# A change to a kernel

A Trainium2 kernel in Tile for eight cores. Each change is traced through the code before it is run; then its result is given, and at the end why.

## The inputs

From the reference program:

~~~python
kernel_name = 'mk_decoder_postln_d1_seqx_r8_066f24'
~~~

The reference program's inputs, by name, type and shape, before any split over the cores:

~~~text
x: bfloat16 [4, 256, 256]
ctx_512: bfloat16 [4, 256, 64]
L0_attn_w_qkv: bfloat16 [768, 256]
L0_attn_b_qkv: bfloat16 [768]
L0_attn_w_out: bfloat16 [256, 256]
L0_attn_b_out: bfloat16 [256]
L0_xattn_W0: bfloat16 [8, 64, 32]
L0_xattn_a_self0: bfloat16 [8, 32]
L0_xattn_a_neigh0: bfloat16 [8, 32]
L0_xattn_b0: bfloat16 [8, 32]
L0_xattn_W1: bfloat16 [8, 256, 32]
L0_xattn_a_self1: bfloat16 [8, 32]
L0_xattn_a_neigh1: bfloat16 [8, 32]
L0_xattn_b1: bfloat16 [8, 32]
L0_ffn_gate_w: bfloat16 [16, 256]
L0_ffn_expert_gate_w: bfloat16 [16, 176, 256]
L0_ffn_expert_up_w: bfloat16 [16, 176, 256]
L0_ffn_expert_down_w: bfloat16 [16, 256, 176]
L0_ffn_shared_gate_w: bfloat16 [704, 256]
L0_ffn_shared_up_w: bfloat16 [704, 256]
L0_ffn_shared_down_w: bfloat16 [256, 704]
L0_ffn_shared_expert_gate_w: bfloat16 [1, 256]
~~~

## The kernel

This version passes the check below. Parts that the changes do not touch are left out, as marked.

~~~python
import numpy as np, ml_dtypes
from concourse import mybir, bass
from concourse.libnrt import PhysicalAddress, logical_to_physical_core_id, get_dma_mask_from_physical
BF = mybir.dt.bfloat16
F32 = mybir.dt.float32
ALU = mybir.AluOpType
ACT = mybir.ActivationFunctionType
AX = mybir.AxisListType
NEG = -1.0e30
def input_shard_spec():
    b = ("core_a", "core_b")
    c = ("core_a", "core_b", "hbm")
# ... lines 13 to 27 left out
def tables():
    bf = ml_dtypes.bfloat16
    ident = np.eye(128, dtype=np.float32)
    P = np.arange(128)
    dcol = 0.2 * ((P % 32)[:, None] == np.arange(8)[None]).astype(np.float32)
    ctab = np.concatenate([ident, dcol], 1).astype(np.float32).astype(bf)
    freq = 10000.0 ** (-(np.arange(16) // 2) / 8.0)
    cs = lambda pos: (np.cos(pos[:, None] * freq[None]), np.sin(pos[:, None] * freq[None]))
    (c0, s0), (c1, s1) = cs(P), cs(P + 128)
    dg = [((P % 32) == gg + 2 * (P // 32)).astype(np.float32)[:, None] for gg in range(2)]
    e8 = ((P % 32) == 8).astype(np.float32)[:, None]
    ctf = np.concatenate([c0, c1, s0, s1] + dg + [e8], 1).astype(np.float32)
    pt, pf = [], []
# ... lines 41 to 47 left out
    crow = np.concatenate([((P % 32) == gg + 2 * (P // 32)) for gg in range(2)] + [(P % 32) == 8])[None].astype(np.float32).astype(bf)
    return ctab, ctf, crow, np.stack(pt).astype(np.float32).astype(bf), np.stack(pf).astype(np.float32)
def kernel(tc, ins, outs):
    nc = tc.nc
    V, S, P, T, SP = nc.vector, nc.scalar, nc.gpsimd, nc.tensor, nc.sync
# ... lines 53 to 60 left out
    with tc.sbuf_pool(name="sb", bufs=1) as sb, tc.sbuf_pool(name="wk", bufs=3) as wk, \
            tc.psum_pool(name="pp", bufs=1) as pp:
        cnt = [0]
        def pt(bank, shape, dt=F32):
            cnt[0] += 1
            return pp.tile(list(shape), dt, name=f"p{cnt[0]}b{bank}", offset=2048 * bank)
        mine1 = sb.tile([128, 1760], BF, name="mine1")
        every1 = sb.tile([128, 8, 1760], BF, name="every1")
        mine2 = sb.tile([128, 896], BF, name="mine2")
        every2 = sb.tile([128, 8, 896], BF, name="every2")
# ... lines 71 to 74 left out
        psp = SP.partition_id()
        xb = sb.tile([128, 2, 256], BF, name="xb")
        SP.dma_start(out=xb[:], in_=g("x")[0].rearrange("(t p) d -> p t d", p=128))
        ctab = sb.tile([128, 136], BF, name="ctab")
        S.dma_start(out=ctab[:], in_=ctab_d[:, :])
        pexp = sb.tile([128, 1], F32, name="pexp")
        V.memset(pexp[:], -0.5)
        epst = sb.tile([128, 1], F32, name="epst")
        V.memset(epst[:], 1e-5)
        dum = sb.tile([128, 2], F32, name="dum")
        S.activation(out=dum[:, 0:1], in_=pexp[:], func=ACT.Exp)
        ctf = sb.tile([128, 67], F32, name="ctf")
# ... lines 87 to 93 stand in the diff
        ctxb = sb.tile([128, 2, 64], BF, name="ctxb")
        S.dma_start(out=ctxb[:], in_=g("ctx_512")[0].rearrange("(t p) d -> p t d", p=128))
        W0 = sb.tile([65, 8, 32], BF, name="W0")
        P.dma_start(out=W0[0:64], in_=g("L0_xattn_W0").rearrange("h f o -> f h o"))
        crow = sb.tile([1, 384], BF, name="crow")
        ab0 = sb.tile([64, 2, 256], BF, name="ab0")
        P.dma_start(out=ab0[:, 0, :], in_=g("L0_xattn_a_self0").rearrange("(t h) o -> t (h o)", t=1).to_broadcast([64, 256]))
        P.dma_start(out=ab0[:, 1, :], in_=g("L0_xattn_a_neigh0").rearrange("(t h) o -> t (h o)", t=1).to_broadcast([64, 256]))
        xo = sb.tile([128, 256], BF, name="xo")
        cxo = sb.tile([128, 64], BF, name="cxo")
# ... lines 104 to 109 stand in the diff
        rows = sb.tile([1, 4, 256], BF, name="rows")
        wg = sb.tile([110, 2, 4, 256], BF, name="wg")
        for i, (ne, ns) in enumerate((("L0_ffn_expert_gate_w", "L0_ffn_shared_gate_w"), ("L0_ffn_expert_up_w", "L0_ffn_shared_up_w"))):
            ev = g(ne).rearrange("e f h -> (e f) h")
            SP.dma_start(out=wg[:, i, 0:3, :], in_=ev[0:330, :].rearrange("(c p) h -> p c h", p=110))
            SP.dma_start(out=wg[0:22, i, 3, :], in_=ev[330:352, :])
            SP.dma_start(out=wg[22:110, i, 3, :], in_=g(ns)[:, :])
        dn = sb.tile([32, 8, 528], BF, name="dn")
        dv = g("L0_ffn_expert_down_w").rearrange("(r e) d f -> e d r f", e=2)
        for e in range(2):
            SP.dma_start(out=dn[:, :, e * 176:(e + 1) * 176], in_=dv[e])
        SP.dma_start(out=dn[:].rearrange("d (q j) f -> d q (j f)", j=2)[:, :, 352:528], in_=g("L0_ffn_shared_down_w").rearrange("d (q f) -> d q f", q=4))
        wout = sb.tile([128, 2, 256], BF, name="wout")
        SP.dma_start(out=wout[:], in_=g("L0_attn_w_out").rearrange("(t p) d -> p t d", p=128))
        SP.dma_start(out=rows[:, 1, :], in_=g("L0_attn_b_out").rearrange("(t f) -> t f", t=1))
        SP.dma_start(out=crow[:], in_=crow_d[:, :])
        SP.dma_start(out=W0[64:65], in_=g("L0_xattn_b0").rearrange("(t h) o -> t h o", t=1))
        SP.dma_start(out=rows[:, 3, :], in_=g("L0_xattn_b1").rearrange("(t h) o -> t (h o)", t=1))
        W1 = sb.tile([128, 2, 8, 32], BF, name="W1")
        for c in range(2):
            SP.dma_start(out=W1[:, c, :, :], in_=g("L0_xattn_W1")[:, c * 128:(c + 1) * 128, :].rearrange("h p o -> p h o"))
        ab1 = sb.tile([128, 2, 256], BF, name="ab1")
        SP.dma_start(out=ab1[:, 0, :], in_=g("L0_xattn_a_self1").rearrange("(t h) o -> t (h o)", t=1).to_broadcast([128, 256]))
        SP.dma_start(out=ab1[:, 1, :], in_=g("L0_xattn_a_neigh1").rearrange("(t h) o -> t (h o)", t=1).to_broadcast([128, 256]))
        gw = sb.tile([17, 256], BF, name="gw")
        SP.dma_start(out=gw[0:16, :], in_=g("L0_ffn_gate_w")[:, :])
        SP.dma_start(out=gw[16:17, :], in_=g("L0_ffn_shared_expert_gate_w")[:, :])
        ident = ctab[:, 0:128]
        dcol = ctab[:, 128:136]
        cosK = ctf[:, 0:32].rearrange("p (c j) -> p c j", c=2)
        sinK = ctf[:, 32:64].rearrange("p (c j) -> p c j", c=2)
        mask_q = ptab[:, 0:256]
        maskT0, maskT1 = ptab[:, 256:320], ptab[:, 320:384]
        def st(shape, dt, name):
            return sb.tile(shape, dt, name=name)
        ones = st([1, 256], BF, "ones")
        scr = st([128, 512], BF, "scr")
        permb = st([128, 128], BF, "permb")
        Ka = st([128, 2, 16, 32], BF, "Ka")
        Qa = st([128, 16, 32], BF, "Qa")
        Va = st([128, 2, 16, 17], BF, "Va")
        PT0 = st([128, 4, 2, 2, 128], BF, "PT0")
# ... lines 152 to 158 stand in the diff
        QT = [st([128, 2, 128], BF, f"QT{i}") for i in range(2)]
        QT2 = [st([128, 2, 128], BF, f"QT2{i}") for i in range(2)]
        kt = [st([128, 2, 16, 8, 2], F32, f"kt{i}") for i in range(2)]
        qt = [st([128, 16, 8, 2], F32, f"qt{i}") for i in range(2)]
        ctS = st([65, 2, 2, 64], BF, "ctS")
        cto = st([64, 128], BF, "cto")
        wst0 = st([64, 2, 8], BF, "wst0")
        wst1 = st([128, 2, 2, 8], BF, "wst1")
        pr0 = st([64, 2, 8, 32], F32, "pr0")
        pr1 = st([128, 2, 2, 8, 32], F32, "pr1")
        wtp = [st([(64, 128)[l], l + 1, 4, 32], BF, f"wtp{l}") for l in range(2)]
        wsp = [st([(64, 128)[l], l + 1, 2, 4, 32], BF, f"wsp{l}") for l in range(2)]
# ... lines 171 to 174 left out
        fl = [st([128, 2, 8, 32], BF, f"fl{l}") for l in range(2)]
        gwT = st([128, 2, 17], BF, "gwT")
        hid = [st([128, 880], BF, f"hid{q}") for q in range(4)]
        ctSf = ctS[:].rearrange("f p c r -> f (p c r)")
        Qaf = Qa[:].rearrange("p h j -> p (h j)")
        Qa4 = Qa[:].rearrange("p (t i) j -> p t i j", t=4)
        MM = dict(skip_group_check=True)
        with tc.collective(replica_groups=[list(range(8))], shared_outs=[every1[:], every2[:], pair[:], every[:]], sems=4) as cc, \
                tc.manual_schedule(engines={mybir.EngineType.PE, mybir.EngineType.DVE, mybir.EngineType.Activation, mybir.EngineType.Pool}):
            V.memset(scr[:], 0.25)
            V.memset(ones[:], 1.0)
            V.memset(every[:], 0.0)
            P.memset(Ka[:, :, :, 16:32], 0.0)
            P.memset(Ka[:, :, :, 16:17], 1.0)
            P.memset(Qa[:, :, 16:32], 0.0)
            P.memset(Va[:, :, :, 16:17], 1.0)
            def warm(n, bank, c=512):
# ... lines 192 to 241 stand in the diff
                    T.transpose(ps[:, c * 110:(c + 1) * 110], wg[:, i, c, k * 128:(k + 1) * 128], ident[0:110, 0:110])
                S.copy(out=mine1[:, (i * 2 + k) * 440:(i * 2 + k + 1) * 440], in_=ps[:])
            def prepL(l, bank):
                ps = pt(bank, (128, 2, 128))
                for gg in range(2):
                    T.matmul(ps[:, gg, :], lhsT=crow[:, gg * 128:(gg + 1) * 128], rhs=ones[:, 0:128], start=(gg == 0), stop=False, **MM)
                def go(rhs_k, k, defer=False):
                    ev = lambda: V.tensor_copy(out=Lt[l][:], in_=ps[:])
                    for gg in range(2):
                        T.matmul(ps[:, gg, :], lhsT=wsp[l][:, k, gg].rearrange("f i r -> f (i r)"), rhs=rhs_k, start=False, stop=(k == l), **MM)
                    if k == l:
                        if defer:
# ... lines 254 to 256 left out
            def prepR(l, bank):
                ps = pt(bank, (128, 256))
                T.matmul(ps[:], lhsT=crow[:, 256:384], rhs=ones[:], start=True, stop=False, **MM)
                def go(rhs_k, defer=False):
                    def ev():
                        V.tensor_copy(out=Rt[l][:], in_=ps[:])
                    for k in range(l + 1):
                        T.matmul(ps[:], lhsT=wtp[l][:, k].rearrange("f i r -> f (i r)"), rhs=rhs_k(k), start=False, stop=(k == l), **MM)
                    if defer:
                        return ev
                    ev()
                return go
            def upair(l, i, bank):
                ps = pt(bank, (128, 2, 256))
                for gg in range(2):
                    T.matmul(ps[:, gg, :], lhsT=Lt[l][32 * i:32 * i + 32, gg, :], rhs=Rt[l][32 * i:32 * i + 32, :], start=(gg == 0), stop=True, tile_position=(32 * i, 0), **MM)
                return ps
            def relu8(dst, ps):
                S.activation(out=dst, in_=ps[:], func=ACT.Relu, scale=0.8)
            def wstart(l, i, bank, ps=None):
                first = ps is None
                if first:
                    ps = pt(bank, (128, 2, 256))
                w0 = 32 * ((i + 1) % 4)
                for j in range(2):
                    T.matmul(ps[:, j, :], lhsT=dcol[w0:w0 + 32, 2 * i + j:2 * i + j + 1].to_broadcast([32, 128]), rhs=Rt[l][w0:w0 + 32, :], start=(first and j == 0), stop=not first, tile_position=(w0, 0), **MM)
                return ps
            def wadd(ps=None, bank=None):
                first = ps is None
                if first:
                    ps = pt(bank, (128, 2, 256))
                T.matmul(ps[:], lhsT=ident, rhs=Ab[:].unsqueeze(1).to_broadcast([128, 2, 256]), start=first, stop=not first, **MM)
# ... lines 289 to 307 stand in the diff
                sq[q] = ps = pt(bank, (128, 2, 2, 256))
# ... lines 309 to 330 stand in the diff
            S.copy(out=QT[1][:], in_=qtp[:, 2:4])
            with nc.allow_low_precision("attention vectors as bf16 matmul operands"):
                V.tensor_reduce(out=wst0[:], in_=pr0[:], axis=AX.X, op=ALU.add)
            P.tensor_copy(out=wtp[0][:, 0, :, 0:8], in_=wst0[:, 1, :].unsqueeze(1).to_broadcast([64, 4, 8]))
            P.tensor_copy(out=wsp[0][:, 0, :, :, 8], in_=wst0[:, 0, :].rearrange("f (i g) -> f g i", g=2))
            def scores(q):
                t0, i0 = q // 2, 2 * (q % 2)
                ps = sq[q]
                for tt in range(2):
                    for b in range(2):
                        r0 = 32 * (i0 + b)
# ... lines 342 to 355 stand in the diff
                c0 = ps[:, :, 0:256].rearrange("p b (t n) -> p b t n", t=2)
                c1 = ps[:, :, 256:384].rearrange("p b (t n) -> p b t n", t=2)
                for b in range(2):
                    T.matmul(c0[:, b, :, 0:64], lhsT=ident, rhs=maskT0.unsqueeze(1).to_broadcast([128, 2, 64]), start=True, stop=False, **MM)
                    T.matmul(c1[:, b], lhsT=ident, rhs=maskT1.unsqueeze(1).to_broadcast([128, 2, 64]), start=False, stop=False, **MM)
                for tt in range(2):
                    for b in range(2):
                        r0 = 32 * (i0 + b)
                        T.matmul(c0[:, b, tt, :], lhsT=KT[t0][r0:r0 + 32, tt, 0:128], rhs=QT2[t0][r0:r0 + 32, tt, :], start=False, stop=True, tile_position=(r0, 0), **MM)
                    for b in range(2):
                        r0 = 32 * (i0 + b)
                        T.matmul(c1[:, b, tt, :], lhsT=KT[t0][r0:r0 + 32, tt, 128:256], rhs=QT2[t0][r0:r0 + 32, tt, 64:128], start=False, stop=True, tile_position=(r0, 0), **MM)
                S.activation(out=PT0[:, q], in_=c0, func=ACT.Exp, scale=0.25)
                S.activation(out=PT1[:, q, :, :, 64:128], in_=c1, func=ACT.Exp, scale=0.25)
            def pvmm(q):
                t0, i0 = 2 * (q // 2), 2 * (q % 2)
                for b in range(2):
                    for tt in range(2):
                        h = 4 * (t0 + tt) + i0 + b
                        T.matmul(op[:, h, :], lhsT=PT0[:, q, b, tt, :], rhs=Va[:, 0, h, :], start=(h == 0), stop=False, **MM)
# ... lines 376 to 438 stand in the diff
            V.tensor_tensor(out=ob[:], in0=op[:, :, 0:16], in1=rd[:].unsqueeze(2).to_broadcast([128, 16, 16]), op=ALU.mult)
            ops_ = pt(0, (128, 2, 128), BF)
            obf = ob[:].rearrange("p h d -> p (h d)")
            for k in range(2):
                T.transpose(ops_[:, k, :], obf[:, k * 128:(k + 1) * 128], ident)
            f0p = pt(6, (128, 2, 256))
            for sl_ in range(2):
                T.matmul(f0p[:, sl_, :], lhsT=ctSf[:, sl_ * 128:(sl_ + 1) * 128], rhs=W0[:].rearrange("f h o -> f (h o)"), start=(sl_ == 0), stop=True, **MM)
            f0v = f0p[:].rearrange("p s (h o) -> p s h o", o=32)
            S.copy(out=fh[0][:, :, :, 0:32], in_=f0v)
            f0s = st([128, 2, 8, 32], F32, "f0s")
            S.copy(out=f0s[:], in_=f0v)
            rps = pt(3, (128, 2, 32), BF)
# ... lines 452 to 458 stand in the diff
            V.scalar_tensor_tensor(out=e0[:, 0, 1], in0=u0[0][:, 1], scalar=0.2, in1=r0_[:, 1], op0=ALU.mult, op1=ALU.add)
            for k in range(2):
# ... lines 461 to 470 stand in the diff
                if stt is None:
                    stt = st([128, 1, 6], F32, "st" + nm)
                    V.bn_stats(out=stt[:, 0, :], in_=src)
                V.bn_aggr(out=mv[:], in_=stt[:])
                rs = st([128, 1], F32, "rstd" + nm)
                ve = st([128, 1], F32, "ve" + nm)
                V.tensor_scalar(out=ve[:], in0=mv[:, 1:2], scalar1=1e-5, scalar2=None, op0=ALU.add)
                P.tensor_tensor(out=rs[:], in0=ve[:], in1=pexp[:], op=ALU.pow)
# ... lines 479 to 481 left out
            V.tensor_reduce(out=ymx[:], in_=y[:], axis=AX.X, op=ALU.max)
            yc = st([128, 256], F32, "yc")
            V.tensor_scalar(out=yc[:].rearrange("n (p c r) -> n c p r", p=2, c=2), in0=y[:].rearrange("n (c p r) -> n c p r", c=2, p=2),
                            scalar1=ymx[:, 0:1], scalar2=None, op0=ALU.subtract)
            Ab = st([128, 256], BF, "Ab")
            V.tensor_scalar(out=Ab[:], in0=yc[:], scalar1=rs1[:, 0:1], scalar2=1e10, op0=ALU.mult, op1=ALU.mult)
            nb1 = st([128, 1], F32, "nb1")
# ... lines 489 to 494 stand in the diff
            h1 = st([128, 256], F32, "h1")
            st2 = st([128, 2, 6], F32, "st2")
            class Gat:
                def __init__(self, l, zpair):
                    self.l, self.zpair, self.z, self.a = l, zpair, {}, {}
                    self.hp, self.ex = [None, None], {}
                    self.hb = ((5, 6), (7, 6))[l]
# ... lines 502 to 504 left out
                def B(self, i):
                    if i < 3:
                        ps = pt(self.zb[i % 2], (128, 2, 2, 128))
                        for j in range(2):
                            for s in range(2):
                                T.matmul(ps[:, j, s, :], lhsT=self.z[i][j][:, s * 128:(s + 1) * 128], rhs=ident, start=(j == 0 and s == 0), stop=True, **MM)
                        aT = wk.tile([128, 2, 2, 128], BF, name="aT", tag="aT")
# ... lines 512 to 515 left out
                    for j in range(2):
                        ps = pt((self.zb[1], self.zl)[j], (128, 2, 128))
                        for s in range(2):
                            T.matmul(ps[:, s, :], lhsT=self.z[i][j][:, s * 128:(s + 1) * 128], rhs=ident, start=(s == 0), stop=True, **MM)
                        aT = wk.tile([128, 2, 128], BF, name="aH", tag="aH")
# ... lines 521 to 531 left out
                def X(self, k):
                    cs = slice(k * 128, (k + 1) * 128)
                    ps = pt((7, 4)[k], (128, 128), BF)
                    T.transpose(ps[:], h0[:, cs], ident)
                    if k == 0:
                        S.copy(out=h0T[:, cs], in_=ps[:])
                    else:
                        V.tensor_copy(out=h0T[:, cs], in_=ps[:])
                def E1(self, k):
                    hp, l = self.hp[k], self.l
                    cs = slice(k * 128, (k + 1) * 128)
                    rd = wk.tile([128, 4], F32, name="rdt", tag="rdt")
                    V.reciprocal(out=rd[:], in_=hp[:, :, 32])
                    num, rdb = hp[:, :, 0:32], rd[:].unsqueeze(2).to_broadcast([128, 4, 32])
                    mn = wk.tile([128, 4, 32], F32, name="mn", tag="mn")
                    V.scalar_tensor_tensor(out=mn[:], in0=num, scalar=0.0, in1=rdb, op0=ALU.min, op1=ALU.mult)
                    ee = wk.tile([128, 4, 32], F32, name="ee", tag="ee")
                    S.activation(out=ee[:], in_=mn[:], func=ACT.Exp)
                    hx = wk.tile([128, 4, 32], F32, name="hx", tag="hx")
                    V.tensor_tensor(out=hx[:], in0=num, in1=rdb, op=ALU.mult)
                    if l == 1:
                        V.scalar_tensor_tensor(out=hx[:], in0=hx[:], scalar=0.0, in1=x1m[:, cs].rearrange("p (h o) -> p h o", o=32), op0=ALU.max, op1=ALU.add)
# ... lines 554 to 556 left out
                def E2(self, k):
                    cs = slice(k * 128, (k + 1) * 128)
                    ee, hx = self.ex[k]
                    if self.l == 0:
                        V.scalar_tensor_tensor(out=h0[:, cs].rearrange("p (h o) -> p h o", o=32), in0=ee[:], scalar=-1.0, in1=hx[:], op0=ALU.add, op1=ALU.max)
                    else:
                        V.tensor_tensor(out=h1[:, cs], in0=ee[:].rearrange("p h o -> p (h o)"), in1=hx[:].rearrange("p h o -> p (h o)"), op=ALU.add)
                def bn(self, k):
                    V.bn_stats(out=st2[:, k, :], in_=h1[:, k * 128:(k + 1) * 128])
            def zgen(i, src, act):
                if i == 3:
                    out_ = []
                    for j in range(2):
                        z = wk.tile([128, 256], BF, name="zh", tag="zh")
                        mx = wk.tile([128, 1], F32, name="mh", tag="mh")
                        a, b = src(j)
                        V.tensor_tensor_reduce(out=z[:], in0=a, in1=b, scale=1.0, scalar=-3e38, op0=ALU.add, op1=ALU.max, accum_out=mx[:])
                        zs = wk.tile([128, 256], BF, name="zsh", tag="zsh")
# ... lines 575 to 577 left out
                z = wk.tile([128, 2, 256], BF, name="z", tag="z")
                mx = wk.tile([128, 2], F32, name="mx", tag="mx")
                for j in range(2):
                    a, b = src(j)
                    V.tensor_tensor_reduce(out=z[:, j, :], in0=a, in1=b, scale=1.0, scalar=-3e38, op0=ALU.add, op1=ALU.max, accum_out=mx[:, j:j + 1])
                zs = wk.tile([128, 2, 256], BF, name="zs", tag="zs")
                if act:
                    nm = wk.tile([128, 1], F32, name="nm", tag="nm")
                    V.tensor_scalar(out=nm[:], in0=mx[:, 1:2], scalar1=-1.0, scalar2=None, op0=ALU.mult)
# ... lines 587 to 590 left out
            def zp0(i):
                return zgen(i, lambda j: (W0p[i][:, j, :], e0[:, i, j, :]) if i in W0p else (e0[:, i, j, :], Ab[:]), 1 if i in (1, 2) else 0)
            g0 = Gat(0, zp0)
            W1p = {}
            wadd(W0p[1])
            g0.A(0)
            g0.A(1)
            g0.B(0)
            wadd(W0p[2])
            g0.A(2)
            g0.B(1)
            wadd(W0p[3])
# ... lines 603 to 611 stand in the diff
            W1p[0] = wadd(bank=2)
            g0.E2(0)
            g0.X(0)
            pl1 = prepL(1, 1)
            g0.E1(1)
            pl1(h0T[:, 0:128], 0)
            warm(1, 0, 384)
            g0.E2(1)
            g0.X(1)
            pr1f = prepR(1, 5)
            for arm in tc.SwitchCoreId([mybir.EngineType.Pool]):
# ... lines 623 to 627 left out
                cc.remote_dma_fused([
                    bass.RemoteDMATransfer(dma_engine_mask=m_, srcs=[h0T[:]], dsts=[bass.Dst(pair[:, me % 2, :], rid=a_.rid, pnc=a_.pnc, write_sem=cc.sems[2].sem)], alu_op=bass.HOSTGEN_ALU_COPY)
                    for m_, a_ in ((pm, pa), (sm, paS))])
            pl1(h0T[:, 128:256], 1)
            W1f = lambda k: W1[:, k].rearrange("f h o -> f (h o)")
# ... lines 633 to 635 left out
            def R(i):
                rl[i] = wk.tile([128, 2, 256], F32, name="r", tag="r")
# ... lines 638 to 644 left out
            W1p[1] = wadd(bank=3)
            f1p = pt(6, (128, 2, 256))
            for s in range(2):
                T.matmul(f1p[:, s, :], lhsT=ones[:, 0:128], rhs=rows[:, 3, :], start=(s == 0), stop=False, **MM)
            warm(2, 4)
            cc.wait_inc(cc.sems[2], 16, acquire=[pair[:]])
            pr1f(lambda k: prv[:, :, k, :])
            warm(2, 7)
            def U(i):
                u1[i] = upair(1, i, i % 2)
            def W(i):
                if i not in W1p:
                    W1p[i] = wadd(bank=2 + i % 2)
                wstart(1, i, None, W1p[i])
# ... lines 659 to 661 left out
            R(0)
            U(1)
            W(1)
            R(1)
# ... lines 666 to 670 left out
            R(2)
            W(2)
            f1v = f1p[:].rearrange("p s (h o) -> p s h o", o=32)
            S.copy(out=fh[1][:, :, :, 0:32], in_=f1v)
            S.copy(out=f0s[:], in_=f1v)
            P.tensor_tensor(out=fl[1][:], in0=f0s[:], in1=fh[1][:, :, :, 0:32], op=ALU.subtract)
# ... lines 677 to 679 left out
            R(3)
# ... lines 681 to 704 left out
            P.tensor_scalar(out=rsh[:], in0=rs[:], scalar1=0.5, scalar2=None, op0=ALU.mult)
            x2 = st([128, 256], F32, "x2")
            P.tensor_scalar(out=x2[:], in0=h1[:], scalar1=mu, scalar2=rs[:, 0:1], op0=ALU.subtract, op1=ALU.mult)
            x2h = st([128, 256], BF, "x2h")
            P.tensor_copy(out=x2h[:], in_=x2[:])
            x2m = st([128, 256], BF, "x2m")
            P.tensor_tensor(out=x2m[:], in0=x2[:], in1=x2h[:], op=ALU.subtract)
            warm(5, 1)
            hT_ = []
            for n, (src, eng) in enumerate(((hch, S.copy), (hcl, V.tensor_copy))):
                xp = pt(n, (128, 2, 128), BF)
                for k in range(2):
                    T.transpose(xp[:, k, :], src[:, k * 128:(k + 1) * 128], ident)
                xt = st([128, 2, 128], BF, f"hcT{n}")
                eng(out=xt[:], in_=xp[:])
# ... lines 720 to 724 left out
            def G1(r, i, k):
                if k == 0:
                    gus[r, i] = pt(GB[r % 3][i], (128, 512))
                T.matmul(gus[r, i][:, 0:440], lhsT=x2T[:, k, :], rhs=every1[:, r, (i * 2 + k) * 440:(i * 2 + k + 1) * 440], start=(k == 0), stop=(k == 1))
# ... lines 729 to 732 left out
            def Gs(r):
                sls[r] = sl = wk.tile([128, 440], F32, name="sl", tag="sl", bufs=5)
                S.activation(out=sl[:], in_=gus[r, 0][:, 0:440], func=ACT.Silu, scale=rs[:, 0:1])
            def P1(r):
                sus[r] = su = wk.tile([128, 440], BF, name="su", tag="su")
                V.tensor_tensor(out=su[:], in0=gus[r, 1][:, 0:440], in1=sls[r][:], op=ALU.mult)
            def P2(r):
                for a, b, e, o in SEG(r):
                    V.tensor_scalar(out=hid[r // 2][:, o:o + b - a], in0=sus[r][:, a:b], scalar1=wm[:, e:e + 1], scalar2=None, op0=ALU.mult)
            ups = {}
            def Gc(r):
                ups[r] = up = wk.tile([128, 440], F32, name="up", tag="up")
                S.copy(out=up[:], in_=gus[r, 1][:, 0:440])
            def Gh(r):
                up = ups.get(r, gus[r, 1])
                for a, b, e, o in SEG(r):
                    V.scalar_tensor_tensor(out=hid[r // 2][:, o:o + b - a], in0=up[:, a:b], scalar=wm[:, e:e + 1], in1=sls[r][:, a:b], op0=ALU.mult, op1=ALU.mult)
            def Hh(r):
                hps = pt({4: 1, 6: 6, 7: 1}.get(r, 0), (128, 4, 128))
                q, j = divmod(r, 2)
                n = 3 + j
                for c in range(n):
                    o = OFF[3 * j + c]
                    T.matmul(hps[:, c, :], lhsT=hid[q][:, o:o + 128], rhs=permb[:], start=(c == 0), stop=True, **MM)
                hts[r] = hT = wk.tile([128, 4, 128], BF, name="hT", tag="hT")
                S.copy(out=hT[:, 0:n], in_=hps[:, 0:n])
            def D(r):
                q, j = divmod(r, 2)
                for c in range(3 + j):
                    n = 7 * q + 3 * j + c
                    T.matmul(y2[:], lhsT=hts[r][0:112 if c == 3 else 128, c, :], rhs=every2[0:112 if c == 3 else 128, :, n * 32:(n + 1) * 32], start=False, stop=(r == 7 and c == 3), **MM)
# ... lines 764 to 766 left out
            cc.wait_inc(cc.sems[0], 16, acquire=[every1[:]])
            cc.wait_inc(cc.sems[1], 16, acquire=[every2[:]])
# ... lines 769 to 792 left out
            V.tensor_scalar(out=den[:], in0=th[:, 1:17], scalar1=-1.0, scalar2=1.0, op0=ALU.mult, op1=ALU.add)
            V.reciprocal(out=den[:], in_=den[:])
            V.scalar_tensor_tensor(out=den[:], in0=th[:, 1:17], scalar=1.0, in1=den[:], op0=ALU.add, op1=ALU.mult)
            wm = st([128, 17], F32, "wm")
            ws = st([128, 1], F32, "ws")
            V.scalar_tensor_tensor(out=wm[:, 0:16], in0=rep[:], scalar=-2e38, in1=den[:], op0=ALU.is_le, op1=ALU.mult, accum_out=ws[:])
            V.tensor_scalar(out=wm[:, 16:17], in0=th[:, 0:1], scalar1=1.0, scalar2=rsh[:, 0:1], op0=ALU.add, op1=ALU.mult)
            V.reciprocal(out=ws[:], in_=ws[:])
            V.tensor_scalar(out=wm[:, 0:16], in0=wm[:, 0:16], scalar1=ws[:, 0:1], scalar2=rs[:, 0:1], op0=ALU.mult, op1=ALU.mult)
# ... lines 802 to 842 left out
            V.tensor_scalar(out=res[:], in0=y2[:], scalar1=mv[:, 0:1], scalar2=rs[:, 0:1], op0=ALU.subtract, op1=ALU.mult)
            for arm in tc.SwitchCoreId([mybir.EngineType.Pool]):
# ... lines 845 to 848 left out
                for c in range(2):
                    cc.remote_dma_fused([
                        bass.RemoteDMATransfer(dma_engine_mask=1 << ms[e], srcs=[res[16 * e + 8 * c:16 * e + 8 * c + 8, :]], dsts=[bass.Dst(every[base + 16 * c:base + 16 * c + 8, e, :], rid=pa.rid, pnc=pa.pnc, write_sem=cc.sems[3].sem)], alu_op=bass.HOSTGEN_ALU_COPY)
                        for e in range(8)])
                if me == 0:
                    cc.wait_inc(cc.sems[3], 128, acquire=[every[:]])
        SP.dma_start(out=out.rearrange("b (q e) d -> (b q) (e d)", e=8), in_=every[:].rearrange("q e d -> q (e d)"))
~~~

## The check

Each version is built for the chip and then run in the instruction-level simulator with its race detector on. The run must end, and the outputs must be finite and agree with the reference within bounds. A version can fail by a data race, a semaphore race, a deadlock, NaN or inf, wrong values, a read of memory that it has not written, or a refusal by the build. The simulator fills memory that was never written with NaN and refuses most reads of bytes that still belong to an earlier tile. Tile gives a tile its slot at its first write; tiles of one tag take their slots in the order in which the code first writes them, while other ready work may be reordered; a deadlock over slots is found when the kernel is built.

## Change 1, to the kernel above

~~~diff
--- before.py
+++ after.py
@@ -87,7 +87,7 @@
         S.dma_start(out=ctf[:], in_=ctf_d[:, :])
         wqkv = sb.tile([128, 6, 256], BF, name="wqkv")
         wq_v = g("L0_attn_w_qkv").rearrange("(t p) d -> p t d", p=128)
-        SP.dma_start(out=wqkv[:, 2:6, :], in_=wq_v[:, 2:6, :])
+        SP.dma_start(out=wqkv[:, 2:4, :], in_=wq_v[:, 2:4, :])
         bq = sb.tile([1, 768], BF, name="bq")
         S.dma_start(out=bq[:], in_=g("L0_attn_b_qkv").rearrange("(t f) -> t f", t=1))
         SP.dma_start(out=wqkv[:, 0:2, :], in_=wq_v[:, 0:2, :])
@@ -104,6 +104,7 @@
         SP.dma_start(out=xo[:], in_=g("x")[0].rearrange("(c p q) d -> p c q d", c=2, p=2)[bass.ds(psp % 2, 1)].rearrange("a c q d -> (a c) q d"))
         ptab = sb.tile([128, 384], BF, name="ptab")
         ptf = sb.tile([128, 2, 16], F32, name="ptf")
+        SP.dma_start(out=wqkv[:, 4:6, :], in_=wq_v[:, 4:6, :])
         SP.dma_start(out=ptf[:].rearrange("p t j -> p (t j)"), in_=ptf_d[bass.ds(psp % 2, 1), :, :].rearrange("a p f -> (a p) f"))
         SP.dma_start(out=ptab[:], in_=ptab_d[bass.ds(psp % 2, 1), :, :].rearrange("a p f -> (a p) f"))
         SP.dma_start(out=cxo[:], in_=g("ctx_512")[0].rearrange("(c p q) d -> p c q d", c=2, p=2)[bass.ds(psp % 2, 1)].rearrange("a c q d -> (a c) q d"))
@@ -152,7 +153,8 @@
         PT1 = st([128, 4, 2, 2, 128], BF, "PT1")
         xT = st([128, 2, 256], BF, "xT")
         xTo = st([128, 2, 2, 64], BF, "xTo")
-        wkvT = st([128, 2, 512], BF, "wkvT")
+        wkT = st([128, 2, 256], BF, "wkT")
+        wvT = st([128, 2, 256], BF, "wvT")
         wqT = st([128, 2, 256], BF, "wqT")
         woT = st([128, 2, 256], BF, "woT")
         KT = [st([128, 2, 256], BF, f"KT{i}") for i in range(2)]
@@ -192,50 +194,20 @@
                 ps = pt(bank, (128, 512))
                 for _ in range(n):
                     T.matmul(ps[:, 0:c], lhsT=scr[:, 0:128], rhs=scr[:, 0:c], start=True, stop=True, **MM)
-            warm(5, 7)
-            V.memset(ctS[64:65], 1.0)
+            warm(4, 7)
             xTp = pt(0, (128, 2, 256), BF)
             for k in range(2):
                 for t in range(2):
                     T.transpose(xTp[:, k, t * 128:(t + 1) * 128], xb[:, t, k * 128:(k + 1) * 128], ident)
             V.tensor_copy(out=xT[:], in_=xTp[:])
-            for k in range(2):
-                wps = pt(1 + k, (128, 512), BF)
-                for t in range(4):
-                    T.transpose(wps[:, t * 128:(t + 1) * 128], wqkv[:, 2 + t, k * 128:(k + 1) * 128], ident)
-                if k == 0:
-                    S.copy(out=wkvT[:, 0], in_=wps[:])
-                else:
-                    V.tensor_copy(out=wkvT[:, 1], in_=wps[:])
-            wqp = pt(3, (128, 2, 256), BF)
-            for k in range(2):
-                for t in range(2):
-                    T.transpose(wqp[:, k, t * 128:(t + 1) * 128], wqkv[:, t, k * 128:(k + 1) * 128], ident)
-            S.copy(out=wqT[:], in_=wqp[:])
-            cps = pt(4, (64, 256), BF)
-            for t in range(2):
-                T.transpose(cps[:, t * 128:(t + 1) * 128], ctxb[:, t, :], ident)
-            V.tensor_copy(out=ctS[0:64].rearrange("f p c r -> f c p r"), in_=cps[:].rearrange("f (c p r) -> f c p r", c=2, p=2))
-            kv = [pt(5 + c, (128, 512)) for c in range(2)]
-            xop = pt(7, (128, 2, 128), BF)
-            def vcopy(c):
-                S.copy(out=Va[:, c, :, 0:16], in_=kv[c][:, 256:512].rearrange("p (h d) -> p h d", d=16))
-            for c in range(2):
-                T.matmul(kv[c][:], lhsT=ones[:, 0:128], rhs=bq[:, 256:768], start=True, stop=False)
+            def wtr(t0, bank):
+                ps = pt(bank, (128, 2, 256), BF)
                 for k in range(2):
-                    T.matmul(kv[c][:], lhsT=xT[:, k, c * 128:(c + 1) * 128], rhs=wkvT[:, k, :], start=False, stop=(k == 1))
-                vcopy(c)
-                if c == 0:
-                    for k in range(2):
-                        T.transpose(xop[:, k, :], xo[:, k * 128:(k + 1) * 128], ident)
-                    S.copy(out=xTo[:].rearrange("p k c r -> p k (c r)"), in_=xop[:])
-            qp = pt(0, (128, 256))
-            T.matmul(qp[:], lhsT=ones[:, 0:128], rhs=bq[:, 0:256], start=True, stop=False)
-            for k in range(2):
-                T.matmul(qp[:], lhsT=xTo[:, k, :, :].rearrange("p c r -> p (c r)"), rhs=wqT[:, k, :], start=False, stop=(k == 1))
-            P.tensor_tensor(out=pr0[:], in0=W0[0:64].unsqueeze(1).to_broadcast([64, 2, 8, 32]), in1=ab0[:].rearrange("f t (h o) -> f t h o", o=32), op=ALU.mult)
-            P.memset(wtp[0][:], 0.0)
-            P.memset(wsp[0][:], 0.0)
+                    for t in range(2):
+                        T.transpose(ps[:, k, t * 128:(t + 1) * 128], wqkv[:, t0 + t, k * 128:(k + 1) * 128], ident)
+                return ps
+            V.tensor_copy(out=wkT[:], in_=wtr(2, 1)[:])
+            S.copy(out=wqT[:], in_=wtr(0, 3)[:])
             def ffw(i, k, bank):
                 ps = pt(bank, (128, 440), BF)
                 for c in range(4):
@@ -289,19 +261,39 @@
                 return ps
             def rope_mul(dst, src, tb):
                 V.tensor_tensor(out=dst.rearrange("p h d w -> p h (d w)"), in0=src.rearrange("p (h j) -> p h j", j=16), in1=tb.unsqueeze(1).to_broadcast([128, 16, 16]), op=ALU.mult)
-            def rope_add(eng, dst, a, b):
+            def rope_add(eng, dst, a, b, eng2=None):
                 eng.tensor_tensor(out=dst[:, :, 0:8], in0=a[:, :, :, 0], in1=b[:, :, :, 1], op=ALU.subtract)
-                eng.tensor_tensor(out=dst[:, :, 8:16], in0=b[:, :, :, 0], in1=a[:, :, :, 1], op=ALU.add)
-            rope_mul(kt[0][:, 0], kv[0][:, 0:256], cosK[:, 0, :])
-            rope_mul(kt[1][:, 0], kv[0][:, 0:256], sinK[:, 0, :])
-            rope_add(P, Ka[:, 0], kt[0][:, 0], kt[1][:, 0])
-            rope_mul(kt[0][:, 1], kv[1][:, 0:256], cosK[:, 1, :])
-            rope_mul(kt[1][:, 1], kv[1][:, 0:256], sinK[:, 1, :])
-            rope_add(P, Ka[:, 1], kt[0][:, 1], kt[1][:, 1])
+                (eng2 or eng).tensor_tensor(out=dst[:, :, 8:16], in0=b[:, :, :, 0], in1=a[:, :, :, 1], op=ALU.add)
+            def proj(bank, lhs, wT, col):
+                ps = pt(bank, (128, 256))
+                T.matmul(ps[:], lhsT=ones[:, 0:128], rhs=bq[:, col:col + 256], start=True, stop=False)
+                for k in range(2):
+                    T.matmul(ps[:], lhsT=lhs(k), rhs=wT[:, k, :], start=False, stop=(k == 1))
+                return ps
+            xc = lambda c: (lambda k: xT[:, k, c * 128:(c + 1) * 128])
+            for c in range(2):
+                kp = proj(5 + c, xc(c), wkT, 256)
+                rope_mul(kt[0][:, c], kp[:], cosK[:, c, :])
+                rope_mul(kt[1][:, c], kp[:], sinK[:, c, :])
+                if c == 0:
+                    rope_add(P, Ka[:, 0], kt[0][:, 0], kt[1][:, 0])
+            xop = pt(7, (128, 2, 128), BF)
+            for k in range(2):
+                T.transpose(xop[:, k, :], xo[:, k * 128:(k + 1) * 128], ident)
+            S.copy(out=xTo[:].rearrange("p k c r -> p k (c r)"), in_=xop[:])
+            qp = proj(0, lambda k: xTo[:, k, :, :].rearrange("p c r -> p (c r)"), wqT, 0)
             rope_mul(qt[0][:], qp[:], ptf[:, 0, :])
             rope_mul(qt[1][:], qp[:], ptf[:, 1, :])
+            rope_add(P, Ka[:, 1], kt[0][:, 1], kt[1][:, 1], V)
             rope_add(V, Qa[:], qt[0][:], qt[1][:])
+            S.copy(out=wvT[:], in_=wtr(4, 2)[:])
+            for c in range(2):
+                vp = proj((1, 3)[c], xc(c), wvT, 512)
+                S.copy(out=Va[:, c, :, 0:16], in_=vp[:].rearrange("p (h d) -> p h d", d=16))
+            P.tensor_tensor(out=pr0[:], in0=W0[0:64].unsqueeze(1).to_broadcast([64, 2, 8, 32]), in1=ab0[:].rearrange("f t (h o) -> f t h o", o=32), op=ALU.mult)
             P.memset(PT1[:, :, :, :, 0:64], 0.0)
+            P.memset(wtp[0][:], 0.0)
+            P.memset(wsp[0][:], 0.0)
             for l in range(2):
                 P.memset(fh[l][:, :, :, 32:33], 1.0)
             def masks(q, bank):
@@ -309,22 +301,17 @@
                 for b in range(2):
                     T.matmul(ps[:, b], lhsT=ident, rhs=mask_q.unsqueeze(1).to_broadcast([128, 2, 256]), start=True, stop=False, **MM)
             sq = {}
-            ffw(0, 0, 3)
-            warm(2, 7)
             ktp = pt(4, (128, 4, 256), BF)
             qtp = pt(5, (128, 4, 128), BF)
             def ktr(c):
                 for t in range(4):
                     T.transpose(ktp[:, t, c * 128:(c + 1) * 128], Ka[:, c].rearrange("p h j -> p (h j)")[:, t * 128:(t + 1) * 128], ident)
-            cop = pt(6, (64, 128), BF)
-            T.transpose(cop[:], cxo[:], ident)
-            S.copy(out=cto[:], in_=cop[:])
             ktr(0)
-            masks(0, 0)
             ktr(1)
             for t in range(4):
                 T.transpose(qtp[:, t, :], Qaf[:, t * 128:(t + 1) * 128], ident)
-            masks(1, 2)
+            masks(0, 0)
+            masks(1, 6)
             V.tensor_copy(out=KT[0][:], in_=ktp[:, 0:2])
             S.copy(out=QT[0][:], in_=qtp[:, 0:2])
             S.copy(out=KT[1][:], in_=ktp[:, 2:4])
@@ -342,14 +329,14 @@
                         T.matmul(ps[:, b, tt, :], lhsT=QT[t0][r0:r0 + 32, tt, :], rhs=KT[t0][r0:r0 + 32, tt, :], start=False, stop=True, tile_position=(r0, 0), **MM)
                 with nc.allow_low_precision("softmax max rounded to bf16"):
                     V.tensor_reduce(out=Qa4[:, 2 * t0:2 * t0 + 2, i0:i0 + 2, 16].rearrange("p t i -> p i t"), in_=ps[:], axis=AX.X, op=ALU.max, negate=True)
-            def requeue(t0, bank):
-                ps = pt(bank, (128, 2, 128), BF)
+            def requeue(q):
+                t0, i0 = q // 2, 2 * (q % 2)
+                ps = pt(2, (128, 2, 128), BF)
+                r = slice(32 * i0, 32 * i0 + 64)
                 for t in range(2):
-                    T.transpose(ps[:, t, :], Qaf[:, (2 * t0 + t) * 128:(2 * t0 + t + 1) * 128], ident)
-                if t0 == 0:
-                    S.copy(out=QT2[t0][:], in_=ps[:])
-                else:
-                    V.tensor_copy(out=QT2[t0][:], in_=ps[:])
+                    c0 = (2 * t0 + t) * 128 + 32 * i0
+                    T.transpose(ps[r, t, :], Qaf[:, c0:c0 + 64], ident)
+                S.copy(out=QT2[t0][r], in_=ps[r])
             def pass2(q, bank):
                 t0, i0 = q // 2, 2 * (q % 2)
                 ps = pt(bank, (128, 2, 512))
@@ -376,63 +363,53 @@
                         T.matmul(op[:, h, :], lhsT=PT1[:, q, b, tt, :], rhs=Va[:, 1, h, :], start=False, stop=True, **MM)
             scores(0)
             scores(1)
-            ffw(0, 1, 5)
-            ffw(1, 0, 4)
-            ffw(1, 1, 7)
-            cc.remote_dma_broadcast_einops(every1[:], mine1[:], remote_sem=cc.sems[0], repeat="R p f -> S p R f")
-            P.memset(wtp[1][:], 0.0)
-            P.memset(wsp[1][:], 0.0)
+            cps = pt(3, (64, 256), BF)
             for t in range(2):
-                P.tensor_tensor(out=pr1[:, t], in0=W1[:], in1=ab1[:, t, :].rearrange("f (h o) -> f h o", o=32).unsqueeze(1).to_broadcast([128, 2, 8, 32]), op=ALU.mult)
-            OFF = (0, 128, 256, 496, 624, 752, 384)
-            dnv = dn[:].rearrange("d (q j) f -> d q (j f)", j=2)
-            dps = pt(6, (128, 28, 32), BF)
-            for n in range(28):
-                q, m = divmod(n, 7)
-                T.transpose(dps[:, n, :], dnv[:, q, OFF[m]:OFF[m] + 128], ident[0:32, 0:32])
+                T.transpose(cps[:, t * 128:(t + 1) * 128], ctxb[:, t, :], ident)
+            S.copy(out=ctS[0:64].rearrange("f p c r -> f c p r"), in_=cps[:].rearrange("f (c p r) -> f c p r", c=2, p=2))
+            ffw(0, 0, 2)
+            requeue(0)
             masks(2, 0)
             scores(2)
-            requeue(0, 7)
-            masks(3, 2)
+            pass2(0, 4)
+            cop = pt(3, (64, 128), BF)
+            T.transpose(cop[:], cxo[:], ident)
+            S.copy(out=cto[:], in_=cop[:])
+            requeue(1)
+            masks(3, 6)
             scores(3)
-            S.copy(out=mine2[:], in_=dps[:].rearrange("p c d -> p (c d)"))
-            cc.remote_dma_broadcast_einops(every2[:], mine2[:], remote_sem=cc.sems[1], repeat="R p f -> S p R f")
-            pra = st([128, 4, 8, 16], F32, "pra")
-            prb = st([128, 4, 8, 8], F32, "prb")
-            prv1 = pr1[:].rearrange("f t k h o -> f (t k) h o")
-            P.tensor_tensor(out=pra[:], in0=prv1[:, :, :, 0:16], in1=prv1[:, :, :, 16:32], op=ALU.add)
-            P.tensor_tensor(out=prb[:], in0=pra[:, :, :, 0:8], in1=pra[:, :, :, 8:16], op=ALU.add)
-            pass2(0, 4)
-            pass2(1, 0)
-            wops = pt(7, (128, 2, 256), BF)
+            op = pt(3, (128, 16, 17))
+            pass2(1, 4)
+            pvmm(0)
+            requeue(2)
+            pass2(2, 0)
+            wops = pt(2, (128, 2, 256), BF)
             for k in range(2):
                 for t in range(2):
                     T.transpose(wops[:, k, t * 128:(t + 1) * 128], wout[:, t, k * 128:(k + 1) * 128], ident)
-            requeue(1, 2)
             V.tensor_copy(out=woT[:], in_=wops[:])
-            warm(1, 3)
-            op = pt(3, (128, 16, 17))
-            pvmm(0)
-            pass2(2, 4)
             pvmm(1)
-            pass2(3, 0)
+            requeue(3)
+            pass2(3, 6)
             prepL(0, 2)(cto[:], 0)
-            evR = prepR(0, 6)(lambda k: ctSf[0:64], defer=True)
+            evR = prepR(0, 4)(lambda k: ctSf[0:64], defer=True)
+            evR()
             pvmm(2)
             y = pt(5, (128, 256))
             for k in range(2):
                 T.matmul(y[:, k * 128:(k + 1) * 128], lhsT=xTo[:, k].rearrange("p c r -> p (c r)"), rhs=ident, start=(k == 0), stop=False, **MM)
             T.matmul(y[:], lhsT=ones[:, 0:128], rhs=rows[:, 1, :], start=False, stop=False, **MM)
+            u0 = {0: upair(0, 0, 1)}
+            r0_ = wk.tile([128, 2, 256], F32, name="r", tag="r")
             pvmm(3)
-            evR()
-            u0 = {0: upair(0, 0, 7)}
-            warm(1, 1)
-            with nc.allow_low_precision("attention vectors as bf16 matmul operands"):
-                V.tensor_reduce(out=wst1[:].rearrange("f t k h -> f (t k) h"), in_=prb[:], axis=AX.X, op=ALU.add)
-            P.tensor_copy(out=wtp[1][:, :, :, 0:8], in_=wst1[:, 1].unsqueeze(2).to_broadcast([128, 2, 4, 8]))
-            P.tensor_copy(out=wsp[1][:, :, :, :, 8], in_=wst1[:, 0].rearrange("f k (i g) -> f k g i", g=2))
-            r0_ = wk.tile([128, 2, 256], F32, name="r", tag="r")
             relu8(r0_[:], u0[0])
+            P.memset(wtp[1][:], 0.0)
+            P.memset(wsp[1][:], 0.0)
+            for t in range(2):
+                P.tensor_tensor(out=pr1[:, t], in0=W1[:], in1=ab1[:, t, :].rearrange("f (h o) -> f h o", o=32).unsqueeze(1).to_broadcast([128, 2, 8, 32]), op=ALU.mult)
+            pra = st([128, 4, 8, 16], F32, "pra")
+            prb = st([128, 4, 8, 8], F32, "prb")
+            prv1 = pr1[:].rearrange("f t k h o -> f (t k) h o")
             rd = st([128, 16], F32, "rd")
             V.reciprocal(out=rd[:], in_=op[:, :, 16])
             ob = st([128, 16, 16], BF, "ob")
@@ -452,7 +429,6 @@
             for k in range(2):
                 T.transpose(rps[:, k, 0:17], gw[:, k * 128:(k + 1) * 128], ident[0:17, 0:17])
             S.copy(out=gwT[:], in_=rps[:, :, 0:17])
-            warm(1, 1, 256)
             oT = st([128, 2, 128], BF, "oT")
             V.scalar_tensor_tensor(out=e0[:, 0, 0], in0=u0[0][:, 0], scalar=0.2, in1=r0_[:, 0], op0=ALU.mult, op1=ALU.add)
             V.tensor_copy(out=oT[:], in_=ops_[:])
@@ -461,10 +437,21 @@
                 T.matmul(y[:], lhsT=oT[:, k, :], rhs=woT[:, k, :], start=False, stop=(k == 1), **MM)
             W0p = {}
             for i in (1, 2, 3):
-                u0[i] = upair(0, i, (1, 0, 6)[i - 1])
-                W0p[i] = wstart(0, i, (2, 4, 7)[i - 1])
+                u0[i] = upair(0, i, (7, 0, 6)[i - 1])
+                W0p[i] = wstart(0, i, (2, 4, 1)[i - 1])
                 relu8(e0[:, i], u0[i])
-            warm(6, 3)
+            ffw(0, 1, 3)
+            ffw(1, 0, 3)
+            ffw(1, 1, 3)
+            cc.remote_dma_broadcast_einops(every1[:], mine1[:], remote_sem=cc.sems[0], repeat="R p f -> S p R f")
+            OFF = (0, 128, 256, 496, 624, 752, 384)
+            dnv = dn[:].rearrange("d (q j) f -> d q (j f)", j=2)
+            dps = pt(3, (128, 28, 32), BF)
+            for n in range(28):
+                q, m = divmod(n, 7)
+                T.transpose(dps[:, n, :], dnv[:, q, OFF[m]:OFF[m] + 128], ident[0:32, 0:32])
+            S.copy(out=mine2[:], in_=dps[:].rearrange("p c d -> p (c d)"))
+            cc.remote_dma_broadcast_einops(every2[:], mine2[:], remote_sem=cc.sems[1], repeat="R p f -> S p R f")
             S.copy(out=permb[:].rearrange("p (e q) -> p e q", e=8), in_=ident.rearrange("p (q e) -> p e q", e=8))
             def ln_stats(src, nm, stt=None):
                 mv = st([128, 2], F32, "mv" + nm)
@@ -489,6 +476,8 @@
             P.tensor_tensor(out=nb1[:], in0=mv[:, 0:1], in1=rs1[:], op=ALU.mult)
             P.tensor_scalar(out=nb1[:], in0=nb1[:], scalar1=-1.0, scalar2=-1.0, op0=ALU.mult, op1=ALU.add)
             P.tensor_tensor(out=fl[0][:], in0=f0s[:], in1=fh[0][:, :, :, 0:32], op=ALU.subtract)
+            P.tensor_tensor(out=pra[:], in0=prv1[:, :, :, 0:16], in1=prv1[:, :, :, 16:32], op=ALU.add)
+            P.tensor_tensor(out=prb[:], in0=pra[:, :, :, 0:8], in1=pra[:, :, :, 8:16], op=ALU.add)
             x1m = st([128, 256], F32, "x1m")
             S.activation(out=x1m[:], in_=y[:], func=ACT.Identity, bias=nb1[:, 0:1], scale=rs1[:, 0:1])
             h0 = st([128, 256], BF, "h0")
@@ -603,9 +592,13 @@
             g0.C(0)
             g0.A(3)
             g0.B(2)
-            warm(1, 1)
+            warm(1, 7)
             g0.C(1)
             g0.B(3)
+            with nc.allow_low_precision("attention vectors as bf16 matmul operands"):
+                V.tensor_reduce(out=wst1[:].rearrange("f t k h -> f (t k) h"), in_=prb[:], axis=AX.X, op=ALU.add)
+            P.tensor_copy(out=wtp[1][:, :, :, 0:8], in_=wst1[:, 1].unsqueeze(2).to_broadcast([128, 2, 4, 8]))
+            P.tensor_copy(out=wsp[1][:, :, :, :, 8], in_=wst1[:, 0].rearrange("f k (i g) -> f k g i", g=2))
             g0.E1(0)
             g0.C(2)
             g0.C(3)
~~~

### Trace

1. The diff in order.
   - Loads: `wqkv[:, 2:6]` is split into `2:4` and a later `4:6`, on the SP queue.
   - Tiles: `wkvT` is replaced by `wkT` and `wvT`.
   - Start: `warm(5, 7)` becomes `warm(4, 7)`, and `V.memset(ctS[64:65], 1.0)` goes. The old K/V/Q transposes and projections are replaced by `wtr` and `proj` on banks 0-3 and 5-7. The `ctS[0:64]` copy moves later.
   - Rope: `rope_add` gains `eng2`. K comes first, then Q, then V.
   - Masks: `masks(1, 2)` becomes `masks(1, 6)`. The `ffw` and `cop` blocks move.
   - `requeue` becomes per quarter q, on bank 2, writing half the partitions.
   - Attention loop: new order and banks. The last three `ffw` parts of `mine1`, all of `mine2` and both broadcasts move after the W0p loop, using bank 3.
   - GAT: `u0[1]` goes to bank 7 and `W0p[3]` to bank 1. `warm(1, 1)` becomes `warm(1, 7)`. The `prb` and `wst1` work moves later.

2. Is each part of `wqkv` loaded before use? `wtr(2, 1)` reads blocks 2 and 3, `wtr(0, 3)` reads 0 and 1, and `wtr(4, 2)` reads 4 and 5. The three DMAs cover 2:4, 0:2 and 4:6, and all are written earlier in the code than the reads. Tile places the waits. Closed.

3. Do the projection columns match? The old rhs columns were `bq[:, 256:768]`, with K in 0:256 and V in 256:512. Now K uses `col=256`, V uses 512 and Q uses 0, each 256 wide. `wtr(2,..)` gives k blocks for rows 256-511 of the weight, and `wtr(4,..)` gives 512-767. `ps[:, k, t*128..]` has shape (128, 2, 256) in bf16, 1024 bytes, within one bank. Closed by the indices.

4. Early banks.
   - `xTp` 0, wk 1, wq 3, kp 5 and 6, `xop` 7, `qp` 0, wv 2, vp 1 and 3.
   - `ktp` takes 4 (4*256*2 = 2048 bytes) and `qtp` takes 5.
   - `masks(0, 0)` is 2*2*256*4 = 4096 bytes, so banks 0 and 1. It follows `vp(0)`'s copy from bank 1 and `rope_mul` from `qp`.
   - `masks(1, 6)` takes 6 and 7, after kp(1) and `xop` are consumed.
   Every earlier reader is written before the next owner's first write. Closed.

5. `rope_add(P, Ka[:, 1], ..., V)`: Pool writes columns 0:8 and VectorE writes 8:16. All operands are SBUF F32 or BF tiles, so Pool touches no PSUM. Column 16 and above come from the memsets `Ka[:, :, :, 16:32]` and `16:17`. `ktr(1)` reads after both writers. Closed.

6. `requeue(q)` by hand.
   - q=0: t0=0, i0=0, r=0:64, columns t*128 to t*128+63.
   - q=1: i0=2, r=64:128, columns t*128+64 to t*128+127.
   - q=2: t0=1, r=0:64, c0=256 and 384.
   - q=3: r=64:128, c0=320 and 448.
   The transpose input is [128, 64] and its output is 64 partitions starting at 0 or 64, a legal column position in the Trainium skill's "TensorE: Matmul & The Clock Gate". `pass2(q)` reads `QT2[t0][r0:r0+32]` with r0=32*(i0+b), which is inside r. Column 16 of those heads is written by `scores(q)`, which precedes `requeue(q)` for each of 0 to 3. The copy reads only `ps[r]`, so the half not written is not read. Closed.

7. Attention banks.
   - `ffw(0,0,2)` is copied out before `requeue(0)` uses bank 2.
   - `masks(2,0)` comes after `scores(0)`'s reduce.
   - `pass2(0,4)` uses 4 and 5 after the KT and QT copies.
   - `cps` and then `cop` use 3 before `op` takes it.
   - `masks(3,6)` follows `scores(1)`.
   - `pass2(1,4)` follows pass2(0)'s exps, `pass2(2,0)` follows scores(2), and `pass2(3,6)` follows scores(3).
   - `prepL(0,2)` follows `requeue(3)`'s copy and `prepR(0,4)` follows pass2(1).
   - `y` takes 5, `u0[0]` takes 1 after pass2(2), and `f0p` takes 6 after pass2(3).
   No reader of an old owner stands after a new owner's first write. Closed.

8. Does `W0p[3]` in bank 1 collide with `zb` inside `Gat`? `W0p[3]` lives until `g0.A(3)`, and `B(0)` and `B(1)` write `zb` banks before that. The assignment of `zb` and `zl` is in the left-out lines 502 to 504, so this stays undecided.

9. Layer-1 pieces. `pr1` is written by Pool before `pra` and `prb`. `wst1` is reduced after `prb`, then `wtp[1]` and `wsp[1]` are filled after their memsets. `prepL(1, 1)` and its `pl1(...)` come after. The wst1 reduce is still under `allow_low_precision`. `OFF` is still defined before `Hh`. Closed.

10. Who now writes `ctS` row 64? The tile is `st([65, 2, 2, 64], BF, "ctS")`. The only printed write is `S.copy(out=ctS[0:64]...)`, covering partitions 0 to 63. The deleted `V.memset(ctS[64:65], 1.0)` has no replacement in any hunk. Its readers remain: `T.matmul(f0p[:, sl_, :], lhsT=ctSf[:, sl_ * 128:(sl_ + 1) * 128], rhs=W0[:]...)`. Both operands have 65 partitions, since `W0[64:65]` holds the bias `L0_xattn_b0`. So row 64 is the ones row that adds the bias, and it is now unwritten.

11. Does another reader avoid it, or is it masked? `evR` uses `ctSf[0:64]`, so it is safe. `f0p` is not: for `sl_` 0 and 1, K=65 and the last contraction term is (row 64) * bias. `ctS` is a bufs=1 tile with its own bytes, which the check fills with NaN. NaN times any bias is NaN, so every element of `f0p` is NaN. `S.copy(out=fh[0][:, :, :, 0:32], in_=f0v)` and `f0s` carry it on, and `fl[0]` is the difference of the two. These are the layer-0 neighbour features, so `h0` and the outputs receive NaN.

12. Is it a refusal instead? The check refuses reads of bytes that still belong to an earlier tile; row 64 belongs to `ctS` itself. Never-written bytes are handled by the NaN fill, so the visible sign is NaN out of the `f0p` matmul, not a refused access. The same defect could be reported as an unwritten read, which is the nearest alternative.

13. Weighing. The missing ones row is certain on every schedule and is met at the `f0p` matmul. The possible bank-1 conflict in `Gat` rests on unseen lines. Steps 2 to 7 and 9 close. The forecast is failure by NaN coming from `ctS[64:65]`.

Verdict before the run: it produces NaN or inf (chance of passing: 3 in 100).

### Result

The version read memory that it had not written, or went out of bounds.

~~~text
concourse.bass_interp.WorkerFailure: Worker process crashed during simulation: 1 (exit code 1), 2 (exit code 1), 3 (exit code 1), 4 (exit code 1), 5 (exit code 1), 6 (exit code 1), 7 (exit code 1), 8 (exit code 1)
Worker 1 raised RuntimeError: Attempt to read data for sbuf tensor ctS_198 (id: 61) accessed memory that's partially uninitialized
(The other workers' errors are in this exception's `raised`, and on stderr.)
~~~

## Why change 1 failed

Another version passed the same check. Against the failing version:

~~~diff
--- before.py
+++ after.py
@@ -185,6 +185,7 @@
                 tc.manual_schedule(engines={mybir.EngineType.PE, mybir.EngineType.DVE, mybir.EngineType.Activation, mybir.EngineType.Pool}):
             V.memset(scr[:], 0.25)
             V.memset(ones[:], 1.0)
+            V.memset(ctS[64:65], 1.0)
             V.memset(every[:], 0.0)
             P.memset(Ka[:, :, :, 16:32], 0.0)
             P.memset(Ka[:, :, :, 16:17], 1.0)
~~~

The diff deletes `V.memset(ctS[64:65], 1.0)` and puts nothing in its place. The only printed write left is `S.copy(out=ctS[0:64]...)`, on partitions 0 to 63 of a `[65, 2, 2, 64]` tile, so row 64 is never written.

The likely reader is the `f0p` matmul, since the message names the tile `ctS_198` and no instruction. `lhsT=ctSf[:, sl_ * 128:(sl_ + 1) * 128]` takes all 65 partitions against the 65 of `W0[:]`. The other printed reader, `ctSf[0:64]`, stays clear. 64 written rows and one unwritten row fit "partially uninitialized". The deciding rule is the message's: a matmul's read that covers unwritten bytes is refused, so no NaN is computed.

The passing kernel has the same matmul and was protected by the memset. The repair's one added line, `V.memset(ctS[64:65], 1.0)`, fills the row and is a cure: row 64 is the ones row that adds `L0_xattn_b0`, loaded into `W0[64:65]`.

A chip would be harmed too (not run). The matmul computes `lhsT.T @ rhs`, so whatever bytes lay in row 64 would multiply the bias in place of 1.0. Every `f0p` element then gets a wrong bias term unless its bias is zero or the bytes happen to be 1.0.

The trace in hindsight. The cause was right, but the forecast form was not: NaN was expected and the simulator refused the read. Step 10 decided it, by finding that no hunk replaces the memset.

Step 12 is false at "not a refused access": the run stopped on a refused read of `ctS_198`. Step 11's "every element of `f0p` is NaN" is also false for this run, because the read was refused before any value was formed.

Step 8 left `zb` open on left-out lines. The passing version keeps `W0p[3]` in bank 1 and passed, so the simulator raised nothing there. The columns, banks and byte sizes of steps 3, 4, 6 and 7 recount correctly. Step 1 is off by one bank, without effect on the forecast: `wtr` and `proj` use banks 0-3, 5 and 6, and bank 7 there holds `xop`.

To carry over. When a change moves a block and drops a partial memset beside it, list every partition that each remaining reader takes and find a writer for each, above all a constant ones row that a matmul contracts with a bias. Expect the simulator to refuse a matmul's partly unwritten SBUF read, not to pass NaN on.
